# Rework of the last batch's drain in the five-engine attention kernel: tail steps, denominator, constant rows and output projection

A Trainium2 kernel in raw Bass, reviewed for correctness before it was run.

## The reference

~~~python
import numpy as np
import jax
import jax.numpy as jnp
def _softmax(x, axis=-1):
    return jax.nn.softmax(x, axis=axis)
def _gelu(x):
    return jax.nn.gelu(x, approximate=True)
def _silu(x):
    return jax.nn.silu(x)
def _sigmoid(x):
    return jax.nn.sigmoid(x)
def _layernorm(x, axis=-1, eps=1e-05):
    m = jnp.mean(x, axis=axis, keepdims=True)
    v = jnp.var(x, axis=axis, keepdims=True)
    return (x - m) / jnp.sqrt(v + eps)
def _scatter_add(tgt, idx, src, axis=0):
    return tgt.at[idx].add(src)
def _segment_sum(src, seg, n):
    return jax.ops.segment_sum(src, seg, n)
kernel_name = 'mk_cond_resid_d1_seqx_r2_c37050'
def setup_inputs(seed: int=0):
    np.random.seed(seed)
    _w = jnp.asarray
    def _rec_inputs():
        import jax
        import jax.numpy as jnp
        _rk = jax.random.key(seed)
        x = 7.22e-05 + 1 * jax.random.normal(jax.random.fold_in(_rk, 1), (8, 512, 1024), jnp.float32)
        _lenS = 512 - jax.random.randint(jax.random.fold_in(_rk, 7), (8,), 0, max(1, 512 // 4) + 1, jnp.int32)
        _lenS2 = 512 - jax.random.randint(jax.random.fold_in(_rk, 8), (8,), 0, max(1, 512 // 4) + 1, jnp.int32)
        cond_2048 = jax.random.bernoulli(jax.random.fold_in(_rk, 11), 0.5063, (8, 1024)).astype(jnp.float32)
        return (x, cond_2048)
    x, cond_2048 = _rec_inputs()
    def _L0_cond_setup():
        import jax, jax.numpy as jnp
        import numpy as np
        NH = 8
        NEG = -1e+30
        key = jax.random.key(seed)
        k1, k2, k3, k4 = jax.random.split(key, 4)
        B, D, T = (4, 512, 1024)
        x = jax.random.normal(k1, (B, D, T), dtype=jnp.float32)
        mask = jax.random.randint(k2, (B, T), 0, 2).astype(jnp.float32)
        lim = float(np.sqrt(6.0 / (D + D)))
        Wq = jax.random.uniform(k3, (D, D), dtype=jnp.float32, minval=-lim, maxval=lim)
        Wo = jax.random.uniform(k4, (D, D), dtype=jnp.float32, minval=-lim, maxval=lim)
        return {'x': x, 'mask': mask, 'Wq': Wq, 'Wo': Wo}
    _L0_cond_all = _L0_cond_setup()
    _L0_cond_in = {k: v for k, v in _L0_cond_all.items() if k in ('Wq', 'Wo')}
    del _L0_cond_all
    return {'x': x, 'cond_2048': cond_2048, 'L0_cond_Wq': _L0_cond_in['Wq'], 'L0_cond_Wo': _L0_cond_in['Wo']}
def reference(x, cond_2048, L0_cond_Wq, L0_cond_Wo):
    import jax
    import jax.numpy as jnp
    def _L0_cond_ref(x, mask, Wq, Wo):
        import jax, jax.numpy as jnp
        import numpy as np
        NH = 8
        NEG = -1e+30
        B, D, T = x.shape
        dk = D // NH
        scale = 1.0 / jnp.sqrt(jnp.asarray(dk, x.dtype))
        xt = jnp.transpose(x, (0, 2, 1))
        q = xt @ Wq.T
        qh = q.reshape(B, T, NH, dk).transpose(0, 2, 1, 3)
        scores = scale * jnp.einsum('bhqd,bhkd->bhqk', qh, qh)
        cmask = mask[:, None, None, :]
        rmask = mask[:, None, :, None]
        logits = (scores * cmask + (1.0 - cmask) * NEG) * rmask
        attn = jax.nn.softmax(logits, axis=-1)
        ctx = jnp.einsum('bhqk,bhkd->bhqd', attn, qh)
        ctx = ctx.transpose(0, 2, 1, 3).reshape(B, T, D)
        out = ctx @ Wo.T
        return jnp.transpose(out, (0, 2, 1))
    x = x + _L0_cond_ref(x, cond_2048, L0_cond_Wq, L0_cond_Wo)
    return x
_drawn_inputs = setup_inputs
def setup_inputs(seed=0):
    import zlib
    import numpy as np
    out = dict(_drawn_inputs(seed))
    spreads = {}
    factors = {}
    for name, (base, spread) in spreads.items():
        noise = np.random.default_rng([zlib.crc32(name.encode()), seed]).standard_normal(out[name].shape)
        drawn = base * np.exp(spread * noise) if base else spread * noise
        out[name] = jnp.asarray(drawn.astype(out[name].dtype))
    for name, factor in factors.items():
        out[name] = (out[name] * factor).astype(out[name].dtype)
    return out
~~~

## The kernel before

This version passed the check below.

Parts that the change does not touch are left out, as marked.

~~~python
from contextlib import ExitStack
import concourse.bass as bass
from concourse import mybir
F32 = mybir.dt.float32
F32R = mybir.dt.float32r
F16 = mybir.dt.float16
I32 = mybir.dt.int32
ALU = mybir.AluOpType
ACT = mybir.ActivationFunctionType
AX = mybir.AxisListType
P = 128
NB, D, T, NH, DK = 8, 512, 1024, 8, 64
NT = T // P
NC = D // P
NP = NH // 2
NG = NB * NP
SCALE = 1.0 / 8.0
NEG = -1e30
NARROW = 576
SEMS = ["wq", "wo", "mask", "iota", "consts", "counts", "prefix", "ready", "chain",
        "ones", "ones_m", "hot", "first_mm", "first", "wq_hi", "wo_hi", "w_lo", "idx",
        "part_mm", "part", "xbar_mm", "mh", "ml", "qb_mm", "qb", "qh", "ql", "const", "constd", "xadd",
        "xt_mm", "xh", "xl", "q_mm", "km", "off", "pad", "tq", "th", "z", "tl", "tv_mm", "v",
        "mx_mm", "mx", "offq", "tb_mm", "nm", "s_mm", "exp", "acc", "pv", "den_mm",
        "den", "num", "rd", "ctx", "sel", "ctx_hi", "ctx_lo", "y_mm", "y"]
SEMS += [f"{n}{i}" for n in ("a", "m", "nmd") for i in range(4)]
SEMS += [f"pl{i}" for i in range(NB)]
SEMS += [f"x{i}" for i in range(16)] + [f"o{i}" for i in range(16)]
class Eng:
    def __init__(self, engine, met=None):
        self.e = engine
        self.met = dict(met or {})
    def wait_ge(self, sem, value):
        if value > self.met.get(sem.name, 0):
            self.e.wait_ge(sem, value)
            self.met[sem.name] = value
class Plan:
    def __init__(self, nc, sb, stack, tag, width, narrow):
        W = self.W = width
        KT = self.KT = -(-W // P)
        KW = self.KW = KT * P
# ... lines 42 to 46 left out
        WX = 2 * self.HQ
# ... lines 48 to 135 left out
def attention_kernel(nc: bass.Bass, xt: bass.AP, maskp: bass.AP, wqt: bass.AP, wot: bass.AP,
                     wqn: bass.AP, out: bass.AP, narrow: int = NARROW):
    with ExitStack() as ctx:
        def sb(name, shape, dt, stack=ctx):
            return stack.enter_context(nc.sbuf_tensor(name, shape, dt))
        S = {n: ctx.enter_context(nc.semaphore("s_" + n)) for n in SEMS}
        G0 = ctx.enter_context(nc.psum_tensor("G0", [P, 1024], F32))
        G1 = ctx.enter_context(nc.psum_tensor("G1", [P, 1024], F32))
        E = ctx.enter_context(nc.psum_tensor("E", [P, 1024], F32))
        O = ctx.enter_context(nc.psum_tensor("O", [P, 1024], F32))
# ... lines 146 to 149 left out
        order_d = nc.dram_tensor("order", (NB * T, 1), I32, kind="Internal").ap()
# ... lines 151 to 184 left out
        READY, PLACED = 4, 5
# ... lines 186 to 268 left out
        class Pe:
# ... lines 270 to 360 left out
            def mx_last(self, g):
                e, w, c = self.e, self.w, self.c
                R = c.rows[-1]
# ... lines 364 to 374 left out
            def s(self, g, kt, h):
# ... lines 376 to 381 left out
                for f in range(2):
                    if t:
                        w.wait_ge(S["exp"], 2 * t - 1 + f)
                    q0, q1 = f * c.HW, (f + 1) * c.HW
                    e.matmul(E[0:R, 512 * f:512 * f + c.HW], c.plane(i, 1, k0, k1, slice(0, c.KS)),
# ... lines 387 to 390 left out
            def pv(self, g, kt):
                e, w, c = self.e, self.w, self.c
                R = c.keys[kt]
                w.wait_ge(S["exp"], 2 * c.unit(g, kt, 1) + 2)
                w.wait_ge(S["v"], g + 1)
                if R == 65:
                    w.wait_ge(S["pad"], 2 * (g // NP + 1))
                if kt == 0 and g:
                    w.wait_ge(S["den"], g)
                for f in range(2):
                    for h in range(2):
                        ins = e.matmul(O[DK * h:DK * (h + 1), 512 * f:512 * f + c.HW],
                                       c.V[g % c.nV][0:R, kt, DK * h:DK * (h + 1)],
                                       c.p(g, kt, h)[0:R, f * c.HW:(f + 1) * c.HW],
                                       start=kt == 0, stop=kt == c.KT - 1)
                ins.then_inc(S["pv"])
            def den(self, g):
                e, w, c = self.e, self.w, self.c
                w.wait_ge(S["acc"], c.added(g, c.KT - 1, 1))
                w.wait_ge(S["num"], g + 1)
                for f in range(2):
                    for h in range(2):
                        ins = e.matmul(O[DK * h:DK * (h + 1), 512 * f:512 * f + c.HW], ones[:, 0:DK],
                                       c.acc[(2 * g + h) % c.nS][:, f * c.HW:(f + 1) * c.HW], start=True, stop=True)
                ins.then_inc(S["den_mm"])
            def y(self, b, n):
                e, w, c = self.e, self.w, self.c
                kt, i = c.tiles[n], c.y_bank[n]
                w.wait_ge(S["ctx_lo"], NP * (b + 1))
                w.wait_ge(S["w_lo"], 2)
                if c.narrow:
                    w.wait_ge(S["ql"], b + 1)
                self.take(i)
                m = 0
                for p in range(NP):
                    for cc, ww in ((c.ch, wo_h), (c.cl, wo_h), (c.ch, wo_l)):
                        ins = e.matmul(G1[:, 512 * i:512 * i + D], cc[:, p, kt * P:(kt + 1) * P], ww[:, p, :],
                                       start=m == 0, stop=m == 11)
                        m += 1
                ins.then_inc(S["y_mm"])
                self.bank[i] = (S["y"], c.KT * b + n + 1)
        class Act:
            def __init__(self, e, c):
                self.e, self.w, self.c = e, Eng(e), c
            def weights(self):
                e, w = self.e, self.w
                w.wait_ge(S["wq"], 16)
                e.activation(wq_h[:, :, :], wq_f[:, :, :], ACT.Copy).then_inc(S["wq_hi"])
                w.wait_ge(S["wo"], 16)
                e.activation(wo_h[:, :, :], wo_f[:, :, :], ACT.Copy).then_inc(S["wo_hi"])
            def x(self, b, n):
                e, w, c = self.e, self.w, self.c
                kt, i = c.tiles[n], c.x_bank[n]
                R = c.rows[kt]
                w.wait_ge(S["xt_mm"], c.KT * b + n + 1)
                if b:
                    w.wait_ge(S["q_mm"], NP * b)
                    if not c.narrow:
                        w.wait_ge(S["y_mm"], c.KT * b)
                part = G1[:, 512 * i:512 * i + D].rearrange("p (c n) -> p c n", c=NC)[:, :, 0:R]
                e.activation(c.xh[:, :, kt * P:kt * P + R], part, ACT.Copy).then_inc(S["xh"])
            def part(self, b):
                e, w, c = self.e, self.w, self.c
                w.wait_ge(S["part_mm"], b + 1)
                if b:
                    w.wait_ge(S["xbar_mm"], b)
                n = 512 * c.part_bank(b)
                e.activation(c.xsum[:, :], G1[:, n:n + D], ACT.Copy).then_inc(S["part"])
            def mean(self, b):
                e, w, c = self.e, self.w, self.c
# ... lines 461 to 467 left out
            def qbar(self, b):
                e, w, c = self.e, self.w, self.c
                w.wait_ge(S["qb_mm"], b + 1)
                if b > 1:
                    w.wait_ge(S["sel"], 3 * NP * (b - 1))
                e.activation(c.qb[:, b % 2, :, :], G1[:, 0:16].rearrange("p (k n) -> p k n", k=NP),
                             ACT.Copy).then_inc(S["qb"])
            def qb(self, g):
                e, w, c = self.e, self.w, self.c
                b, p = divmod(g, NP)
                w.wait_ge(S["tq"], g + 1)
                if b > 1:
                    w.wait_ge(S["ql"], b - 1)
                e.activation(c.qb[:, b % 2, p, 0:1], c.Tq[g % c.nQ][:, c.W:c.W + 1], ACT.Copy).then_inc(S["qb"])
            def pad(self, b, h):
                e, w, c = self.e, self.w, self.c
                w.wait_ge(S["km"], b + 1)
                if b:
                    w.wait_ge(S["pv"], c.KT * NP * b)
                    w.wait_ge(S["acc"], c.added(NP * b - 1, c.KT - 1, h))
                else:
                    w.wait_ge(S["w_lo"], 2)
                e.activation(c.P4[h][DK:DK + 1, :], c.km[DK:DK + 1, 0:c.W], ACT.Copy, scale=-1.0,
                             bias=1.0).then_inc(S["pad"])
# ... lines 492 to 513 left out
            def th(self, g):
                e, w, c = self.e, self.w, self.c
                w.wait_ge(S["tq"], g + 1)
                if g:
                    w.wait_ge(S["tl"], g)
                    w.wait_ge(S["mx_mm"], c.MU * g)
                    for h in range(2):
                        i = c.buf(g - 1, h)
                        w.wait_ge(S[f"m{i}"], c.loaded(g - 1))
                        w.wait_ge(S[f"a{i}"], 32 * c.fills(g - 1))
                e.activation(c.Th[:, :], c.Tq[g % c.nQ][:, 0:c.W], ACT.Copy).then_inc(S["th"])
            def z(self, g, h):
                e, w, c = self.e, self.w, self.c
                w.wait_ge(S["ones"], 1)
                w.wait_ge(S["tq"], g + 1)
                w.wait_ge(S["mx_mm"], c.MU * g)
                part, r = slice(DK * h, DK * h + DK), h * c.rot
                if r:
                    e.activation(c.Z[h][part, 0:r], c.Tq[g % c.nQ][part, c.W - r:c.W], ACT.Copy)
                e.activation(c.Z[h][part, r:], c.Tq[g % c.nQ][part, 0:c.W - r], ACT.Copy).then_inc(S["z"])
            def nm(self, g):
                e, w, c = self.e, self.w, self.c
                w.wait_ge(S["tb_mm"], g + 1)
                if g >= 2:
                    for h in range(2):
                        w.wait_ge(S[f"nmd{c.buf(g - 2, h)}"], c.nmd * c.fills(g - 2))
                e.activation(c.nm[g % 2][:, :], G0[0:c.MU, 0:P], ACT.Copy, scale=-1.0).then_inc(S["nm"])
            def exp(self, g, kt, h):
                e, w, c = self.e, self.w, self.c
                t, R = c.unit(g, kt, h), c.rows[kt]
                g0, k0, h0 = c.p_before(g, kt, h)
                if g0 >= 0:
                    w.wait_ge(S["pv"], c.KT * g0 + k0 + 1)
                    w.wait_ge(S["acc"], c.added(g0, max(1, k0), h0))
                else:
                    w.wait_ge(S["w_lo"], 2)
                for f in range(2):
                    w.wait_ge(S["s_mm"], 2 * t + 1 + f)
                    e.activation(c.p(g, kt, h)[0:R, f * c.HW:(f + 1) * c.HW], E[0:R, 512 * f:512 * f + c.HW], ACT.Exp,
                                 scale=SCALE).then_inc(S["exp"])
            def num(self, g):
                e, w, c = self.e, self.w, self.c
                w.wait_ge(S["pv"], c.KT * (g + 1))
                if g:
                    w.wait_ge(S["ctx_lo"], g)
                e.activation(c.halves_sb(c.cf), c.halves(O), ACT.Copy).then_inc(S["num"])
            def den(self, g):
                e, w, c = self.e, self.w, self.c
                w.wait_ge(S["den_mm"], g + 1)
                if g and c.narrow:
                    w.wait_ge(S["ctx"], g)
                elif g:
                    w.wait_ge(S["sel"], 3 * g)
                e.activation(c.halves_sb(c.rd), c.halves(O), ACT.Copy).then_inc(S["den"])
            def ctx(self, g):
                e, w, c = self.e, self.w, self.c
                b, p = divmod(g, NP)
                if c.narrow:
                    w.wait_ge(S["ctx"], g + 1)
                else:
                    w.wait_ge(S["sel"], 3 * (g + 1))
                if c.narrow and b:
                    w.wait_ge(S["y_mm"], c.KT * b)
                if not c.narrow:
                    w.wait_ge(S["q_mm"], NP * (b + 1))
                e.activation(c.ch[:, p, 0:c.W], c.cf[:, :], ACT.Copy).then_inc(S["ctx_hi"])
            def const_out(self, b):
                e, w, c = self.e, self.w, self.c
                w.wait_ge(S["const"], b + 1)
                e.dma_start(c.const[0:DK, :], c.const[DK:P, :]).then_inc(S["constd"], 16)
        class Dve:
            def __init__(self, e, c):
                self.e, self.w, self.c = e, Eng(e), c
            def begin(self):
                e, c = self.e, self.c
                for i in () if c.narrow else range(c.nM):
# ... lines 590 to 592 left out
                if c.narrow:
                    e.memset(c.km[:, c.W:], 1.0)
                e.memset(c.mx[:, :, :], 0.0).then_inc(S["ones"])
            def weights(self):
                e, w = self.e, self.w
                w.wait_ge(S["wq_hi"], 1)
                e.tensor_tensor(wq_l[:, :, :], wq_f[:, :, :], wq_h[:, :, :].bitcast(F32),
                                ALU.subtract).then_inc(S["w_lo"])
                w.wait_ge(S["wo_hi"], 1)
                e.tensor_tensor(wo_l[:, :, :], wo_f[:, :, :], wo_h[:, :, :].bitcast(F32),
                                ALU.subtract).then_inc(S["w_lo"])
            def x(self, b, n):
                e, w, c = self.e, self.w, self.c
                kt, i = c.tiles[n], c.x_bank[n]
                R = c.rows[kt]
                w.wait_ge(S["xh"], c.KT * b + n + 1)
                part = G1[:, 512 * i:512 * i + D].rearrange("p (c n) -> p c n", c=NC)[:, :, 0:R]
                e.tensor_tensor(c.xl[:, :, kt * P:kt * P + R], part, c.xh[:, :, kt * P:kt * P + R].bitcast(F32),
                                ALU.subtract).then_inc(S["xl"])
            def km(self, b):
                e, w, c = self.e, self.w, self.c
                if c.narrow and b:
                    w.wait_ge(S["pad"], 2 * b)
                    w.wait_ge(S["offq"], b)
                e.tensor_scalar(c.km[:, 0:c.W], row16[:, 0:c.W], cnt[:, b:b + 1], None, ALU.is_lt).then_inc(S["km"])
            def off(self, b):
# ... lines 619 to 622 left out
                e.tensor_scalar(c.off[:, :], row16[0:1, 0:c.W], live[:, b:b + 1], NEG, ALU.is_ge,
                                ALU.mult).then_inc(S["off"])
            def tq(self, g):
                e, w, c = self.e, self.w, self.c
# ... lines 627 to 634 left out
                e.tensor_tensor(c.halves_sb(c.Tq[g % c.nQ]), c.halves_q(G1), c.halves_sb(c.km),
                                ALU.mult).then_inc(S["tq"])
            def v(self, g):
                e, w, c = self.e, self.w, self.c
                v, full = c.V[g % c.nV], c.W // P
                w.wait_ge(S["tv_mm"], g + 1)
                if g >= c.nV:
                    w.wait_ge(S["pv"], c.KT * (g - c.nV + 1))
                ins = e.tensor_copy(v[:, 0:full, :], G1[:, 0:full * P].rearrange("p (t n) -> p t n", n=P))
                if full < c.KT:
                    ins = e.tensor_copy(v[0:c.keys[full], full, :], G1[0:c.keys[full], full * P:c.KW])
                ins.then_inc(S["v"])
            def ql(self, b):
                e, w, c = self.e, self.w, self.c
                w.wait_ge(S["qh"], b + 1)
                e.tensor_tensor(c.cl[:, :, c.W:c.KW], c.qb[:, b % 2, :, 0:1].to_broadcast([P, NP, c.KW - c.W]),
                                c.ch[:, :, c.W:c.KW].bitcast(F32), ALU.subtract).then_inc(S["ql"])
            def tl(self, g):
                e, w, c = self.e, self.w, self.c
# ... lines 654 to 659 left out
                e.tensor_tensor(c.Tl[:, :], c.Tq[g % c.nQ][:, 0:c.W], c.Th[:, :].bitcast(F32),
                                ALU.subtract).then_inc(S["tl"])
            def mx(self, g, kt, h):
                e, w, c = self.e, self.w, self.c
                u, R = 2 * kt + h, c.rows[kt]
                w.wait_ge(S["mx_mm"], c.MU * g + u + 1)
                w.wait_ge(S["ones"], 1)
                if g >= 2 and u == 0:
                    w.wait_ge(S["tb_mm"], g - 1)
                k = h * (c.KT - 1 if c.narrow else c.KT) + kt
                e.reduce_max(c.mx[0:R, g % 2, k:k + 1], c.halves(G0)[0:R], AX.XY).then_inc(S["mx"])
            def mx_last(self, g):
                e, w, c = self.e, self.w, self.c
                R = 2 * c.rows[-1]
                w.wait_ge(S["mx_mm"], c.MU * (g + 1))
                e.reduce_max(c.mx[0:R, g % 2, c.MU - 1:c.MU], c.halves(G0)[0:R], AX.XY).then_inc(S["mx"])
            def rd(self, g, i):
                e, w, c = self.e, self.w, self.c
                n = c.W // 8
                w.wait_ge(S["den"], g + 1)
                e.reciprocal(c.rd[:, i * n:(i + 1) * n], c.rd[:, i * n:(i + 1) * n]).then_inc(S["rd"])
            def ctx(self, g):
                e, w, c = self.e, self.w, self.c
                w.wait_ge(S["rd"], 8 * (g + 1))
                w.wait_ge(S["num"], g + 1)
                e.tensor_tensor(c.cf[:, :], c.cf[:, :], c.rd[:, :], ALU.mult).then_inc(S["ctx"])
            def ctx_lo(self, g):
                e, w, c = self.e, self.w, self.c
                p = g % NP
                w.wait_ge(S["ctx_hi"], g + 1)
                e.tensor_tensor(c.cl[:, p, 0:c.W], c.cf[:, :], c.ch[:, p, 0:c.W].bitcast(F32),
                                ALU.subtract).then_inc(S["ctx_lo"])
            def sel(self, g):
                e, w, c = self.e, self.w, self.c
                b, p = divmod(g, NP)
                w.wait_ge(S["ctx"], g + 1)
                w.wait_ge(S["qb"], b + 1)
                e.tensor_tensor(c.cf[:, :], c.cf[:, :], c.km[:, :], ALU.mult).then_inc(S["sel"])
                e.tensor_scalar(c.rd[:, :], c.km[:, :], -1.0, 1.0, ALU.mult, ALU.add).then_inc(S["sel"])
                w.wait_ge(S["sel"], 3 * g + 2)
                e.scalar_tensor_tensor(out=c.cf[:, :], in0=c.rd[:, :], scalar=c.qb[:, b % 2, p, 0:1], in1=c.cf[:, :],
                                       op0=ALU.mult, op1=ALU.add).then_inc(S["sel"])
            def ml(self, b):
                e, w, c = self.e, self.w, self.c
                w.wait_ge(S["mh"], b + 1)
                e.scalar_tensor_tensor(out=c.ml, in0=G1[:, 512:528].rearrange("p (k n) -> p k n", k=NC),
                                       scalar=1.0 / (32 * T), in1=c.mh.bitcast(F32), op0=ALU.mult,
                                       op1=ALU.subtract).then_inc(S["ml"])
            def y(self, b, n):
                e, w, c = self.e, self.w, self.c
                kt, i = c.tiles[n], c.y_bank[n]
                x = c.xs[c.slot(b, kt)]
                w.wait_ge(S["y_mm"], c.KT * b + n + 1)
                if n == 0 and c.narrow:
                    w.wait_ge(S["const"], b + 1)
                    w.wait_ge(S[f"x{c.slot(b, kt)}"], 16 * c.use(b, kt))
                e.tensor_tensor(x[:, :], G1[:, 512 * i:512 * i + D], x[:, :], ALU.add).then_inc(S["y"])
        class Pool:
            def __init__(self, e, c):
# ... lines 719 to 736 left out
                if n > 1:
                    w.wait_ge(S[f"o{s}"], 16 * (n - 1))
                e.indirect_dma_start(
                    out=c.xs[s][:, :], out_offset=None, in_=xt,
                    in_offset=bass.IndirectOffsetOnAxis(ap=idx[:, b, kt:kt + 1], axis=0)).then_inc(S[f"x{s}"], 16)
            def store(self, b, kt):
                e, w, c = self.e, self.w, self.c
                s = c.slot(b, kt)
                if kt < c.KT:
                    w.wait_ge(S["y"], c.KT * b + c.tiles.index(kt) + 1)
                else:
                    w.wait_ge(S["xadd"], len(c.last) * b + kt - c.KT + 1)
                e.indirect_dma_start(
                    out=out, out_offset=bass.IndirectOffsetOnAxis(ap=idx[:, b, kt:kt + 1], axis=0),
                    in_=c.xs[s][:, :], in_offset=None).then_inc(S[f"o{s}"], 16)
            def xadd(self, b, kt):
                e, w, c = self.e, self.w, self.c
                x = c.xs[c.slot(b, kt)]
                w.wait_ge(S["const"], b + 1)
                w.wait_ge(S["constd"], 16 * (b + 1))
                w.wait_ge(S[f"x{c.slot(b, kt)}"], 16 * c.use(b, kt))
                e.tensor_tensor(x[:, :], x[:, :], c.const[:, :], ALU.add).then_inc(S["xadd"])
            def acc(self, g, kt, h):
                e, w, c = self.e, self.w, self.c
                t, R, a = c.unit(g, kt, h), c.keys[kt], c.acc[(2 * g + h) % c.nS]
                w.wait_ge(S["exp"], 2 * t + 2)
                if R == 65:
                    w.wait_ge(S["pad"], 2 * (g // NP) + h + 1)
                if kt == 1:
                    if 2 * g >= c.nS:
                        w.wait_ge(S["den_mm"], g - c.nS // 2 + 1)
                    before = c.p(g, 0, h)
                else:
                    w.wait_ge(S["acc"], c.added(g, kt - 1, h))
                    before = a
                e.tensor_tensor(a[0:R, :], c.p(g, kt, h)[0:R, :], before[0:R, :], ALU.add).then_inc(S["acc"])
            def end(self):
                c = self.c
                for b in (NB - 2, NB - 1):
                    for kt in range(NT):
                        self.w.wait_ge(S[f"o{c.slot(b, kt)}"], 16 * c.use(b, kt))
        class Sp:
            def __init__(self, e, c):
                self.e, self.w, self.c = e, Eng(e), c
            def idx(self, b):
                self.w.wait_ge(S[f"pl{b}"], 16 * NT)
                self.e.dma_start(idx[:, b, :], order_d[b * T:(b + 1) * T, 0:1].rearrange(
                    "(p t) o -> p (t o)", p=P)).then_inc(S["idx"], 16)
            def nm(self, g, h):
                e, w, c = self.e, self.w, self.c
                i = c.buf(g, h)
                w.wait_ge(S["nm"], g + 1)
                w.wait_ge(S["ones_m" if c.narrow else "ones"], 1)
                if g >= c.nM // 2:
                    w.wait_ge(S["s_mm"], 2 * c.unit(g - c.nM // 2, c.KT - 1, h) + 2)
                K, R = c.MU // 2, c.rows[-1]
                e.dma_start(c.plane(i, 2, 0, K * P, slice(DK, DK + 1)).bitcast(F32),
                            c.nm[g % 2][h * K:(h + 1) * K, :].bitcast(F32)).then_inc(S[f"nmd{i}"], 16)
                if c.narrow:
                    e.dma_start(c.plane(i, 2, K * P, c.W, slice(DK, DK + 1)).bitcast(F32),
                                c.nm[g % 2][c.MU - 1:c.MU, h * R:(h + 1) * R].bitcast(F32)).then_inc(S[f"nmd{i}"], 16)
            def load(self, g, h):
                e, w, c = self.e, self.w, self.c
# ... lines 800 to 803 left out
                w.wait_ge(S["th"], g + 1)
                w.wait_ge(S["ones_m" if c.narrow else "ones"], 1)
                if g0 >= 0:
                    w.wait_ge(S["s_mm"], 2 * c.unit(g0, c.KT - 1, h) + 2)
                e.dma_start(c.planes(i, slice(0, DK)).bitcast(F32),
                            hi[:, None, :].to_broadcast([DK, 3, c.W])).then_inc(S[f"m{i}"], 16)
                e.dma_start(c.A[i][DK:P, :].bitcast(F32), hi).then_inc(S[f"a{i}"], 16)
                w.wait_ge(S["tl"], g + 1)
                e.dma_start(c.plane(i, 0, 0, c.W, slice(DK, P)).bitcast(F32), lo).then_inc(S[f"m{i}"], 16)
                e.dma_start(c.A[i][0:DK, :].bitcast(F32), lo).then_inc(S[f"a{i}"], 16)
                if not c.narrow or g % NP < 2:
                    w.wait_ge(S["off"], g // NP + 1)
                    e.dma_start(c.plane(i, 1, 0, c.W, slice(DK + 1, DK + 2)).bitcast(F32),
                                c.off[:, :]).then_inc(S[f"m{i}"], 16)
                if c.narrow and g % NP < 2:
                    w.wait_ge(S["offq"], g // NP + 1)
                    e.dma_start(c.plane(i, 2, 0, c.W, slice(DK + 2, DK + 3)).bitcast(F32),
                                c.offq[:, :]).then_inc(S[f"m{i}"], 16)
        STEPS = range(-2, NG + 2)
        Q_PARTS = {0: (0, (0, 1)), 2: (0, (2, 3)), 3: (1, (0, 1)), 5: (1, (2, 3))}
        Q_LATE = {2: (0, (0, 1)), 3: (0, (2, 3)), 4: (1, (0, 1)), 5: (1, (2, 3))}
        PV_PARTS = {6: (0, 1), 8: (2, 3), 1: (4,)}
        DEN_AT, Z_AT, V_AT = 4, (7, 9), 8
        CTX_AT = (1, 0, 2, 1)
        MX_EARLY = {9: 0, 6: 7, 7: 8}
        MX_MID = {5: 6}
        MX_LATE = {0: 1, 1: 2, 2: 3, 3: 4, 4: 5}
        Y_PARTS = {(1, 1): (0, 1, 2, 3, 4)}
        RD_PARTS = {5: (0,), 6: (1, 2), 7: (3, 4, 5), 8: (6, 7)}
        X_PARTS = {(1, 9): (0, 1), (2, 0): (2, 3), (2, 1): (4,)}
        X_FIRST = {0: (0, 1, 2), 1: (3, 4)}
        def here(g):
            return 0 <= g < NG
        def batch(b):
            return 0 <= b < NB
        def mx_units(g, j, parts):
            if parts is not MX_MID and g % NP == 2 and j < 2:
                parts = MX_LATE if parts is MX_EARLY else MX_EARLY
            g += 2 if j == 9 else 1
# ... lines 843 to 868 left out
        def pe_narrow(e):
            u = Pe(e, pn)
            for g in STEPS:
                for j in range(10):
# ... lines 873 to 883 left out
                        u.q(g + 2, half, parts[:1])
                    for k in mx_units(g, j, MX_MID):
                        mx(u, *k)
                    for half, parts in q_part(g, j):
                        u.q(g + 2, half, parts[1:])
                    if j == 7 and here(g + 2):
                        u.tv(g + 2)
                    if j == 8 and here(g + 1):
                        u.tb(g + 1)
                    for k in pv_units(g, j):
                        u.pv(*k)
                    if j == DEN_AT and here(g - 1):
                        u.den(g - 1)
                    if g > -2:
                        for x in x_units(g, j):
                            u.x(*x)
                        for b in mean_steps(g, j)[0]:
                            u.part(b)
                        for b in mean_steps(g, j)[1]:
                            u.mean(b)
                    for y in y_units(g, j):
                        u.y(*y)
                    for k in mx_units(g, j, MX_LATE):
                        mx(u, *k)
                    if here(g):
                        u.s(g, j // 2, j % 2)
        def act_narrow(e):
            u = Act(e, pn)
            u.weights()
            u.offq(0)
            for g in STEPS:
                b, p = divmod(g, NP)
                for j in range(10):
                    if j == DEN_AT + 1 and here(g - 1):
                        u.den(g - 1)
                    if p == 0 and batch(b) and j in (5, 6):
# ... lines 920 to 925 left out
                        u.th(g + 1)
                    if j == 8 and here(g + 1):
                        u.nm(g + 1)
                    if j == Z_AT[1] and here(g + 2):
                        u.z(g + 2, 1)
                    if j == CTX_AT[p] and here(g - 2):
                        u.ctx(g - 2)
                    if j == DEN_AT - 1 and here(g - 1):
                        u.num(g - 1)
                    for x in x_units(g, j):
                        u.x(*x)
                    for m_ in mean_steps(g, j)[0]:
                        u.part(m_)
                    for m_ in mean_steps(g, j)[1]:
                        u.mean(m_)
                    for y in y_units(g, j):
                        if y[1] == 0:
                            u.const(y[0])
                            u.const_out(y[0])
                    if p == 2 and batch(b) and j == 9:
                        u.qh(b)
                    if p == 2 and b >= 0 and batch(b + 1) and j == 5:
                        u.offq(b + 1)
                    if here(g):
                        u.exp(g, j // 2, j % 2)
        def dve_narrow(e):
            u = Dve(e, pn)
            u.begin()
            u.weights()
            u.km(0)
            u.off(0)
            for g in STEPS:
                b, p = divmod(g, NP)
                for j in range(10):
                    for k in mx_units(g, j, MX_EARLY):
# ... lines 961 to 970 left out
                        u.y(*y)
                    for k in mx_units(g, j, MX_LATE):
                        mx(u, *k)
                    if j == CTX_AT[p] and here(g - 2):
                        u.ctx_lo(g - 2)
                    if j == V_AT and here(g + 2):
                        u.v(g + 2)
                    if j == 5 and here(g + 2):
                        u.tq(g + 2)
                    for i in RD_PARTS.get(j, ()) if here(g - 1) else ():
                        u.rd(g - 1, i)
                    if j == 2 and here(g + 1):
                        u.tl(g + 1)
                    if p == 1 and b >= 0 and batch(b + 1) and j == 8:
                        u.km(b + 1)
                    if p == 2 and b >= 0 and batch(b + 1) and j == 8:
                        u.off(b + 1)
                    if p == 3 and batch(b) and j == 0:
                        u.ql(b)
        def pool_narrow(e):
            u = Pool(e, pn)
            u.begin()
            for n in range(5):
                u.gather(0, pn.tiles[n])
            for kt in range(5, NT):
                u.gather(0, kt)
            for tt in range(NT):
                u.order(1, tt)
            for g in STEPS:
                b, p = divmod(g, NP)
                for j in range(10):
                    if here(g) and j >= 2:
                        u.acc(g, j // 2, j % 2)
                    after, before = p == 1 and batch(b - 1), p == 1 and b >= 0 and batch(b + 1)
                    for n in range(5) if j == 1 else ():
                        if after:
                            u.store(b - 1, pn.tiles[n])
                        if after and 1 <= n <= 3:
                            u.xadd(b - 1, 4 + n)
                            u.store(b - 1, 4 + n)
                        if before and n >= 2:
                            u.gather(b + 1, pn.tiles[n - 2])
                    if before and j in (2, 3):
                        u.gather(b + 1, pn.tiles[j + 1])
                    if before and j in (4, 5, 6):
                        u.gather(b + 1, j + 1)
                    if p == 2 and b >= 0 and batch(b + 2) and j >= 6:
                        u.order(b + 2, j - 6)
                    if p == 3 and b >= 0 and batch(b + 2) and j in (0, 2, 4, 6):
                        u.order(b + 2, 4 + j // 2)
            u.end()
        def sp_narrow(e):
            u = Sp(e, pn)
            u.idx(1)
            for g in STEPS:
                b, p = divmod(g, NP)
                if p == 0 and b > 0 and batch(b + 1):
                    u.idx(b + 1)
                for h in range(2):
                    if here(g + 1):
                        u.nm(g + 1, h)
                for h in range(2):
                    if here(g + 2):
                        u.load(g + 2, h)
        def pe_wide(e):
            u = Pe(e, pw)
            for b in range(NB):
                u.part(b)
                u.mean(b)
                u.qbar(b)
                for kt in range(NT):
                    u.x(b, kt)
                for p in range(NP):
                    u.q(NP * b + p, 0)
# ... lines 1045 to 1101 left out
        def pool_wide(e):
# ... lines 1103 to 1105 left out
                    u.order(b, tt)
                for kt in range(NT):
                    u.gather(b, kt)
                for g in range(NP * b, NP * b + NP):
                    for kt in range(1, NT):
                        u.acc(g, kt, 0)
                        u.acc(g, kt, 1)
                for n in range(NT):
                    u.store(b, pw.tiles[n])
            u.end()
        def sp_wide(e):
            u = Sp(e, pw)
            for b in range(NB):
                u.idx(b)
                for g in range(NP * b, NP * b + NP):
                    u.load(g, 0)
                    u.load(g, 1)
                    u.nm(g, 0)
                    u.nm(g, 1)
        block = ctx.enter_context(nc.Block())
        @block.tensor
        def _(e):
            pe_prepare(e)
            e.wait_ge(S["ready"], READY)
            n = e.value_load(flag[0:1, 0:1])
            with e.If(n < narrow + 1):
                pe_narrow(e)
            with e.Else():
                pe_wide(e)
# ... lines 1135 to 1147 left out
            with e.If(n < narrow + 1):
                dve_narrow(e)
            with e.Else():
                dve_wide(e)
        @block.gpsimd
        def _(e):
            pool_prepare(e)
            e.wait_ge(S["ready"], READY)
            n = e.value_load(flag[0:1, 0:1])
            with e.If(n < narrow + 1):
                pool_narrow(e)
            with e.Else():
                pool_wide(e)
        @block.sync
        def _(e):
            sp_prepare(e)
            e.wait_ge(S["ready"], READY)
            n = e.value_load(flag[0:1, 0:1])
            with e.If(n < narrow + 1):
                sp_narrow(e)
            with e.Else():
                sp_wide(e)
def kernel(**inputs):
# ... lines 1171 to 1186 left out
    args = [nc.dram_tensor(n, a.shape, _mybir.dt.from_np(a.dtype), kind="ExternalInput").ap()
            for n, a in arrays.items()]
    args.append(nc.dram_tensor("out", (NB * T, D), _mybir.dt.float32, kind="ExternalOutput").ap())
# ... lines 1190 to 1194 left out
~~~

## The change

The change shortens the pipeline drain by ending the step loop at the last group and writing its tail out by hand. The constant row of the last batch is computed early into G0. The last denominator goes to G1 without the final pool addition, and the last output projection is split by pair and tile over G0 and E so that normalisation, split, matmul and store overlap tile by tile. The final waits for the stores move from Pool to SP, and the Pool branch is swapped so that the narrow body comes second.

~~~diff
--- before.py
+++ after.py
@@ -21,9 +21,9 @@
         "ones", "ones_m", "hot", "first_mm", "first", "wq_hi", "wo_hi", "w_lo", "idx",
         "part_mm", "part", "xbar_mm", "mh", "ml", "qb_mm", "qb", "qh", "ql", "const", "constd", "xadd",
         "xt_mm", "xh", "xl", "q_mm", "km", "off", "pad", "tq", "th", "z", "tl", "tv_mm", "v",
         "mx_mm", "mx", "offq", "tb_mm", "nm", "s_mm", "exp", "acc", "pv", "den_mm",
-        "den", "num", "rd", "ctx", "sel", "ctx_hi", "ctx_lo", "y_mm", "y"]
+        "den", "num", "rd", "ctx", "sel", "const_mm", "ctx_hi", "ctx_lo", "y_mm", "y"]
 SEMS += [f"{n}{i}" for n in ("a", "m", "nmd") for i in range(4)]
 SEMS += [f"pl{i}" for i in range(NB)]
 SEMS += [f"x{i}" for i in range(16)] + [f"o{i}" for i in range(16)]
 class Eng:
@@ -428,8 +428,54 @@
                                        start=m == 0, stop=m == 11)
                         m += 1
                 ins.then_inc(S["y_mm"])
                 self.bank[i] = (S["y"], c.KT * b + n + 1)
+            def const_last(self, b):
+                e, w, c = self.e, self.w, self.c
+                w.wait_ge(S["ql"], b + 1)
+                w.wait_ge(S["w_lo"], 2)
+                w.wait_ge(S["nm"], NG)
+                m = 0
+                for p in range(NP):
+                    for cc, ww in ((c.ch, wo_h), (c.cl, wo_h), (c.ch, wo_l)):
+                        ins = e.matmul(G0[:, 0:D], cc[:, p, c.KW - P:c.KW], ww[:, p, :], start=m == 0, stop=m == 11)
+                        m += 1
+                ins.then_inc(S["const_mm"])
+            def y_last(self, kt, pairs):
+                e, w, c = self.e, self.w, self.c
+                b, (ps, i) = NB - 1, ((G0, 0), (G0, 1), (E, 0), (E, 1), (G0, 0))[kt]
+                if kt == 0:
+                    w.wait_ge(S["const"], NB)
+                if kt in (2, 3):
+                    w.wait_ge(S["exp"], 2 * c.U * NG)
+                if kt == 4:
+                    w.wait_ge(S["y"], c.KT * b + 1)
+                for p in pairs:
+                    w.wait_ge(S["ctx_lo"], NP * b + p + 1 + (kt if p == NP - 1 else 0))
+                    for n, (cc, ww) in enumerate(((c.ch, wo_h), (c.cl, wo_h), (c.ch, wo_l))):
+                        ins = e.matmul(ps[:, 512 * i:512 * i + D], cc[:, p, kt * P:(kt + 1) * P], ww[:, p, :],
+                                       start=p == 0 and n == 0, stop=p == NP - 1 and n == 2)
+                if NP - 1 in pairs:
+                    ins.then_inc(S["y_mm"])
+            def den_last(self, last):
+                e, w, c = self.e, self.w, self.c
+                g = NG - 1
+                if last:
+                    w.wait_ge(S["exp"], 2 * c.U * NG)
+                    w.wait_ge(S["pad"], 2 * NB)
+                else:
+                    w.wait_ge(S["acc"], c.added(g, c.KT - 2, 1))
+                    self.take(0)
+                    self.take(1)
+                for f in range(2):
+                    for h in range(2):
+                        part, cols = G1[DK * h:DK * (h + 1), 512 * f:512 * f + c.HW], slice(f * c.HW, (f + 1) * c.HW)
+                        if last:
+                            ins = e.matmul(part, ones[0:DK + 1, 0:DK], c.P4[h][0:DK + 1, cols], start=False, stop=True)
+                        else:
+                            e.matmul(part, ones[:, 0:DK], c.acc[(2 * g + h) % c.nS][:, cols], start=True, stop=False)
+                if last:
+                    ins.then_inc(S["den_mm"])
         class Act:
             def __init__(self, e, c):
                 self.e, self.w, self.c = e, Eng(e), c
             def weights(self):
@@ -576,8 +622,20 @@
                     w.wait_ge(S["y_mm"], c.KT * b)
                 if not c.narrow:
                     w.wait_ge(S["q_mm"], NP * (b + 1))
                 e.activation(c.ch[:, p, 0:c.W], c.cf[:, :], ACT.Copy).then_inc(S["ctx_hi"])
+            def const_last(self, b):
+                e, w, c = self.e, self.w, self.c
+                w.wait_ge(S["const_mm"], 1)
+                w.wait_ge(S["constd"], 16 * b)
+                w.wait_ge(S["xadd"], len(c.last) * b)
+                e.activation(c.const[DK:P, :], G0[DK:P, 0:D], ACT.Copy).then_inc(S["const"])
+            def ctx_last(self, kt):
+                e, w, c = self.e, self.w, self.c
+                lo, hi = kt * P, min(c.W, kt * P + P)
+                w.wait_ge(S["ctx"], NG + kt)
+                w.wait_ge(S["y_mm"], c.KT * (NB - 1))
+                e.activation(c.ch[:, NP - 1, lo:hi], c.cf[:, lo:hi], ACT.Copy).then_inc(S["ctx_hi"])
             def const_out(self, b):
                 e, w, c = self.e, self.w, self.c
                 w.wait_ge(S["const"], b + 1)
                 e.dma_start(c.const[0:DK, :], c.const[DK:P, :]).then_inc(S["constd"], 16)
@@ -688,8 +746,37 @@
                 p = g % NP
                 w.wait_ge(S["ctx_hi"], g + 1)
                 e.tensor_tensor(c.cl[:, p, 0:c.W], c.cf[:, :], c.ch[:, p, 0:c.W].bitcast(F32),
                                 ALU.subtract).then_inc(S["ctx_lo"])
+            def rd_last(self, kt):
+                e, w, c = self.e, self.w, self.c
+                lo, hi = kt * P, min(c.W, kt * P + P)
+                w.wait_ge(S["den_mm"], NG)
+                for f in range(2):
+                    n0, n1 = max(lo, f * c.HW), min(hi, (f + 1) * c.HW)
+                    if n0 < n1:
+                        q = 512 * f - f * c.HW
+                        ins = e.reciprocal(c.rd[:, n0:n1], G1[:, q + n0:q + n1])
+                ins.then_inc(S["rd"])
+            def ctx_last(self, kt):
+                e, w, c = self.e, self.w, self.c
+                lo, hi = kt * P, min(c.W, kt * P + P)
+                w.wait_ge(S["rd"], 8 * (NG - 1) + kt + 1)
+                w.wait_ge(S["num"], NG)
+                e.tensor_tensor(c.cf[:, lo:hi], c.cf[:, lo:hi], c.rd[:, lo:hi], ALU.mult).then_inc(S["ctx"])
+            def ctx_lo_last(self, kt):
+                e, w, c = self.e, self.w, self.c
+                lo, hi = kt * P, min(c.W, kt * P + P)
+                w.wait_ge(S["ctx_hi"], NG + kt)
+                e.tensor_tensor(c.cl[:, NP - 1, lo:hi], c.cf[:, lo:hi], c.ch[:, NP - 1, lo:hi].bitcast(F32),
+                                ALU.subtract).then_inc(S["ctx_lo"])
+            def y_last(self, kt):
+                e, w, c = self.e, self.w, self.c
+                b, (ps, i) = NB - 1, ((G0, 0), (G0, 1), (E, 0), (E, 1), (G0, 0))[kt]
+                x = c.xs[c.slot(b, kt)]
+                w.wait_ge(S["y_mm"], c.KT * b + kt + 1)
+                w.wait_ge(S[f"x{c.slot(b, kt)}"], 16 * c.use(b, kt))
+                e.tensor_tensor(x[:, :], ps[:, 512 * i:512 * i + D], x[:, :], ALU.add).then_inc(S["y"])
             def sel(self, g):
                 e, w, c = self.e, self.w, self.c
                 b, p = divmod(g, NP)
                 w.wait_ge(S["ctx"], g + 1)
@@ -742,9 +829,9 @@
             def store(self, b, kt):
                 e, w, c = self.e, self.w, self.c
                 s = c.slot(b, kt)
                 if kt < c.KT:
-                    w.wait_ge(S["y"], c.KT * b + c.tiles.index(kt) + 1)
+                    w.wait_ge(S["y"], c.KT * b + (kt if c.narrow and b == NB - 1 else c.tiles.index(kt)) + 1)
                 else:
                     w.wait_ge(S["xadd"], len(c.last) * b + kt - c.KT + 1)
                 e.indirect_dma_start(
                     out=out, out_offset=bass.IndirectOffsetOnAxis(ap=idx[:, b, kt:kt + 1], axis=0),
@@ -769,13 +856,8 @@
                 else:
                     w.wait_ge(S["acc"], c.added(g, kt - 1, h))
                     before = a
                 e.tensor_tensor(a[0:R, :], c.p(g, kt, h)[0:R, :], before[0:R, :], ALU.add).then_inc(S["acc"])
-            def end(self):
-                c = self.c
-                for b in (NB - 2, NB - 1):
-                    for kt in range(NT):
-                        self.w.wait_ge(S[f"o{c.slot(b, kt)}"], 16 * c.use(b, kt))
         class Sp:
             def __init__(self, e, c):
                 self.e, self.w, self.c = e, Eng(e), c
             def idx(self, b):
@@ -818,9 +900,14 @@
                 if c.narrow and g % NP < 2:
                     w.wait_ge(S["offq"], g // NP + 1)
                     e.dma_start(c.plane(i, 2, 0, c.W, slice(DK + 2, DK + 3)).bitcast(F32),
                                 c.offq[:, :]).then_inc(S[f"m{i}"], 16)
-        STEPS = range(-2, NG + 2)
+            def end(self):
+                c = self.c
+                for b in (NB - 2, NB - 1):
+                    for kt in range(NT):
+                        self.w.wait_ge(S[f"o{c.slot(b, kt)}"], 16 * c.use(b, kt))
+        STEPS, LAST = range(-2, NG), NG - 1
         Q_PARTS = {0: (0, (0, 1)), 2: (0, (2, 3)), 3: (1, (0, 1)), 5: (1, (2, 3))}
         Q_LATE = {2: (0, (0, 1)), 3: (0, (2, 3)), 4: (1, (0, 1)), 5: (1, (2, 3))}
         PV_PARTS = {6: (0, 1), 8: (2, 3), 1: (4,)}
         DEN_AT, Z_AT, V_AT = 4, (7, 9), 8
@@ -829,8 +916,9 @@
         MX_MID = {5: 6}
         MX_LATE = {0: 1, 1: 2, 2: 3, 3: 4, 4: 5}
         Y_PARTS = {(1, 1): (0, 1, 2, 3, 4)}
         RD_PARTS = {5: (0,), 6: (1, 2), 7: (3, 4, 5), 8: (6, 7)}
+        RD_LAST = {5: (0, 1, 2), 6: (3, 4, 5), 7: (6, 7)}
         X_PARTS = {(1, 9): (0, 1), (2, 0): (2, 3), (2, 1): (4,)}
         X_FIRST = {0: (0, 1, 2), 1: (3, 4)}
         def here(g):
             return 0 <= g < NG
@@ -889,8 +977,12 @@
                     if j == 7 and here(g + 2):
                         u.tv(g + 2)
                     if j == 8 and here(g + 1):
                         u.tb(g + 1)
+                    if g == LAST and j == 2:
+                        u.const_last(b)
+                    if g == LAST and j in (3, 5):
+                        u.y_last(j // 2 - 1, (0, 1))
                     for k in pv_units(g, j):
                         u.pv(*k)
                     if j == DEN_AT and here(g - 1):
                         u.den(g - 1)
@@ -906,8 +998,21 @@
                     for k in mx_units(g, j, MX_LATE):
                         mx(u, *k)
                     if here(g):
                         u.s(g, j // 2, j % 2)
+            u.y_last(0, (2,))
+            u.y_last(1, (2,))
+            u.den_last(False)
+            u.pv(LAST, pn.KT - 1)
+            u.den_last(True)
+            u.y_last(2, (0, 1, 2))
+            u.y_last(0, (3,))
+            u.y_last(3, (0, 1, 2))
+            u.y_last(1, (3,))
+            u.y_last(2, (3,))
+            u.y_last(4, (0, 1, 2))
+            u.y_last(3, (3,))
+            u.y_last(4, (3,))
         def act_narrow(e):
             u = Act(e, pn)
             u.weights()
             u.offq(0)
@@ -931,8 +1036,13 @@
                     if j == CTX_AT[p] and here(g - 2):
                         u.ctx(g - 2)
                     if j == DEN_AT - 1 and here(g - 1):
                         u.num(g - 1)
+                    if g == LAST and j == 8:
+                        u.ctx(g - 1)
+                    if g == LAST and j == 3:
+                        u.const_last(b)
+                        u.const_out(b)
                     for x in x_units(g, j):
                         u.x(*x)
                     for m_ in mean_steps(g, j)[0]:
                         u.part(m_)
@@ -947,8 +1057,11 @@
                     if p == 2 and b >= 0 and batch(b + 1) and j == 5:
                         u.offq(b + 1)
                     if here(g):
                         u.exp(g, j // 2, j % 2)
+            u.num(LAST)
+            for kt in range(pn.KT):
+                u.ctx_last(kt)
         def dve_narrow(e):
             u = Dve(e, pn)
             u.begin()
             u.weights()
@@ -976,18 +1089,42 @@
                     if j == V_AT and here(g + 2):
                         u.v(g + 2)
                     if j == 5 and here(g + 2):
                         u.tq(g + 2)
-                    for i in RD_PARTS.get(j, ()) if here(g - 1) else ():
+                    for i in (RD_LAST if g == LAST else RD_PARTS).get(j, ()) if here(g - 1) else ():
                         u.rd(g - 1, i)
+                    if g == LAST and j == 7:
+                        u.ctx(g - 1)
+                    if g == LAST and j == 8:
+                        u.ctx_lo(g - 1)
                     if j == 2 and here(g + 1):
                         u.tl(g + 1)
                     if p == 1 and b >= 0 and batch(b + 1) and j == 8:
                         u.km(b + 1)
                     if p == 2 and b >= 0 and batch(b + 1) and j == 8:
                         u.off(b + 1)
                     if p == 3 and batch(b) and j == 0:
                         u.ql(b)
+            u.rd_last(0)
+            u.ctx_last(0)
+            u.rd_last(1)
+            u.ctx_lo_last(0)
+            u.ctx_last(1)
+            u.rd_last(2)
+            u.ctx_lo_last(1)
+            u.ctx_last(2)
+            u.y_last(0)
+            u.rd_last(3)
+            u.ctx_lo_last(2)
+            u.ctx_last(3)
+            u.y_last(1)
+            u.rd_last(4)
+            u.ctx_lo_last(3)
+            u.ctx_last(4)
+            u.y_last(2)
+            u.ctx_lo_last(4)
+            u.y_last(3)
+            u.y_last(4)
         def pool_narrow(e):
             u = Pool(e, pn)
             u.begin()
             for n in range(5):
@@ -998,9 +1135,9 @@
                 u.order(1, tt)
             for g in STEPS:
                 b, p = divmod(g, NP)
                 for j in range(10):
-                    if here(g) and j >= 2:
+                    if here(g) and 2 <= j < (8 if g == LAST else 10):
                         u.acc(g, j // 2, j % 2)
                     after, before = p == 1 and batch(b - 1), p == 1 and b >= 0 and batch(b + 1)
                     for n in range(5) if j == 1 else ():
                         if after:
@@ -1017,9 +1154,13 @@
                     if p == 2 and b >= 0 and batch(b + 2) and j >= 6:
                         u.order(b + 2, j - 6)
                     if p == 3 and b >= 0 and batch(b + 2) and j in (0, 2, 4, 6):
                         u.order(b + 2, 4 + j // 2)
-            u.end()
+            for kt in pn.last:
+                u.xadd(NB - 1, kt)
+                u.store(NB - 1, kt)
+            for kt in range(pn.KT):
+                u.store(NB - 1, kt)
         def sp_narrow(e):
             u = Sp(e, pn)
             u.idx(1)
             for g in STEPS:
@@ -1031,8 +1172,9 @@
                         u.nm(g + 1, h)
                 for h in range(2):
                     if here(g + 2):
                         u.load(g + 2, h)
+            u.end()
         def pe_wide(e):
             u = Pe(e, pw)
             for b in range(NB):
                 u.part(b)
@@ -1111,9 +1253,8 @@
                         u.acc(g, kt, 0)
                         u.acc(g, kt, 1)
                 for n in range(NT):
                     u.store(b, pw.tiles[n])
-            u.end()
         def sp_wide(e):
             u = Sp(e, pw)
             for b in range(NB):
                 u.idx(b)
@@ -1121,8 +1262,9 @@
                     u.load(g, 0)
                     u.load(g, 1)
                     u.nm(g, 0)
                     u.nm(g, 1)
+            u.end()
         block = ctx.enter_context(nc.Block())
         @block.tensor
         def _(e):
             pe_prepare(e)
@@ -1153,12 +1295,12 @@
         def _(e):
             pool_prepare(e)
             e.wait_ge(S["ready"], READY)
             n = e.value_load(flag[0:1, 0:1])
-            with e.If(n < narrow + 1):
+            with e.If(n > narrow):
+                pool_wide(e)
+            with e.Else():
                 pool_narrow(e)
-            with e.Else():
-                pool_wide(e)
         @block.sync
         def _(e):
             sp_prepare(e)
             e.wait_ge(S["ready"], READY)
~~~

## The check

The check is the build for the chip, then a run in the instruction-level simulator with its race detector on. The run must end, and the outputs must be finite and agree with the reference within bounds. The ways it can end:

A. it passes
B. a data race: two accesses to the same memory (SBUF, PSUM or DRAM) that nothing orders, a PSUM bank conflict among them
C. a semaphore race: a wait that different increments can meet, or an increment or clear that is not ordered with a wait and can change what the wait sees
D. deadlock or hang: instructions wait on each other for ever, whether the build finds the cycle, the simulator stops, or the run times out
E. NaN or inf turns up in an output or on the way
F. wrong values: finite, but they differ from the reference by more than the check allows
G. a read of memory that was never written or still holds another tile's data, or an access out of bounds
H. the build refuses the kernel: no space, an operand or instruction that the hardware rules do not allow, or a check of the builder such as low-precision accumulation
I. the chip stops the program with an error

## The review, before the run

Numbers for the narrow path: W=576, KT=5, KW=640, NG=32, LAST=31 (b=7, p=3).

**Least trusted: PE `const_last` at step 31, j=2.** It needs only columns 576:640, the qbar columns, but it reads `cc[:, p, c.KW - P:c.KW]`, which is columns 512:640, from `ch` and `cl` for all four p. Columns 512:576 are ordinary context columns. ACT writes them with `c.ch[:, p, 0:c.W]` and DVE with `c.cl[:, p, 0:c.W]`. The method waits on `ql` 8, `w_lo` 2 and `nm` 32, and never on `ctx_lo`. By pair:
- p=0: ACT `ctx(28)` runs at step 30, j=2. PE has since waited for every exp of group 30 in `pv(30, 4)`. DVE `ctx_lo(28)` precedes `ql(7)`. Ordered.
- p=2: `ctx(30)` runs at j=8 and depends on `den_mm` 31, which PE raises at j=4 after `const_last`. Ordered.
- p=3: the old data is long finished. `ctx_last` follows ACT's own wait on `const_mm`. Ordered.
- p=1: `CTX_AT[3]` is 1, so ACT `ctx(29)` and DVE `ctx_lo(29)` run at step 31, j=1. PE's newest ACT knowledge is from `s(31,0,1)`, whose wait `2 * t - 1 + f` covers `exp(31,0,0)`, an ACT j=0 instruction. ACT issues `ctx(29)` after that. `exp(31,0,1)`, which would cover it, is awaited only by `s(31,1,0)`, after `const_last`. On DVE, `ql(7)` is at j=0, before `ctx_lo(29)`. The other direction is open too: `ctx(29)` waits only on `ctx` 30 and `y_mm` 35.

So PE's read of `ch[:, 1, 512:576]` and ACT's write of it are unordered, and so are PE's read of `cl[:, 1, 512:576]` and DVE's write. The two run close together in time. `y_last(0, (0, 1))` does wait for `ctx_lo` 30, but one step later. The damaged values reach only G0 rows 0:63, which ACT does not copy (`G0[DK:P, 0:D]`). The output would therefore stay right while the accesses still race.

**Closed suspicions**
- G0 bank 0: `nm` 32 closes the old reader. ACT's constant copy is closed by `const` 8 before `y_last(0)`. Tile 4's reuse waits for `y` 36.
- E banks: `y_last(2)` and `y_last(3)` wait for all exps.
- G1: `take(0)` and `take(1)` precede the `start=True` matmuls. PE writes only G0 and E after `den_last(True)`.
- Denominator: acc holds kt 0..3, and `P4[h][0:65]` adds tile 4 and the pad row. The two h halves lie in different quadrants, so `start=True` clears nothing of the other half. The Trainium skill's PSUM page gives that rule.
- `rd_last` columns: kt=2 splits at 288 into `G1[:, 256:288]` and `G1[:, 512:608]`; kt=4 reads `G1[:, 736:800]`. Both are right.
- Counts: `rd` is 248 then +1 per tile; `ctx` 31 then 32..36; `ctx_hi` and `ctx_lo` likewise; `y_mm` and `y` 35 then 36..40 in tile order, which `store` now expects.
- `const`: waits on `constd` 112 and `xadd` 21 protect the old rows. Pool's `xadd` waits for `const` 8 and `constd` 128.
- Deadlock: PE's y order 0, 1, 2, 3, 4 matches DVE's. Each `ctx_lo_last(kt)` comes before the y that needs it. PE's wait for `const` at j=3 needs `s(31,1,0)`, already issued.
- Reuse of `cf` and `rd`: `num(31)` waits for `ctx_lo` 31. `rd_last` follows DVE's wait on `ctx_hi` 31, which implies `ctx(30)` is complete.
- The store waits moved to SP cover the same `o` semaphores on both paths.

**Not visible:** the definition of `c.U`, the dtypes of `ones`, acc and P4 (mixed in one accumulation group), support for `n > narrow`, and where DVE calls `ctx(g - 2)`.

Chances: A 15%, B 74%, C 1%, D 3%, E 1%, F 2%, G 1%, H 2%, I 1%.

Forecast: B.

## The result

The version failed with a data race.

~~~text
RaceCondition: Single-core race (core 0)
READ(n_ctx_h) without proper synchronization with prior op WRITE(n_ctx_h) which is Activation instruction #1008, but this READ is only synchronized with Activation instructions through #1007.
Prior Instruction I-17230 : ACT Activation wait:S[s_ctx]>=30 out=[dt.float32r@n_ctx_h_set+640:[[2560, 128], [1, 576]]] in=[dt.float32@n_cf_set:[[576, 128], [1, 576]], 0, 1, 0] func=ActivationFunctionType.Copy  update:S[s_ctx_hi]++1
Current Instruction I-5869 :  PE Matmult out=[dt.float32@G0_set:[[1024, 128], [1, 512]]] in=[dt.float32r@wo_h_set+512:[[2048, 128], [1, 512]], dt.float32r@n_ctx_h_set+1152:[[2560, 128], [1, 128]]] start_tensor_calc=False stop_tensor_calc=False tile_size=(128, 128) tile_position=(0, 0) 
~~~

## The repair

A later version passed the same check. Against the failing version:

~~~diff
--- before.py
+++ after.py
@@ -428,18 +428,19 @@
                                        start=m == 0, stop=m == 11)
                         m += 1
                 ins.then_inc(S["y_mm"])
                 self.bank[i] = (S["y"], c.KT * b + n + 1)
             def const_last(self, b):
                 e, w, c = self.e, self.w, self.c
                 w.wait_ge(S["ql"], b + 1)
                 w.wait_ge(S["w_lo"], 2)
                 w.wait_ge(S["nm"], NG)
+                w.wait_ge(S["ctx_lo"], NP * b + 2)
                 m = 0
                 for p in range(NP):
                     for cc, ww in ((c.ch, wo_h), (c.cl, wo_h), (c.ch, wo_l)):
                         ins = e.matmul(G0[:, 0:D], cc[:, p, c.KW - P:c.KW], ww[:, p, :], start=m == 0, stop=m == 11)
                         m += 1
                 ins.then_inc(S["const_mm"])
             def y_last(self, kt, pairs):
                 e, w, c = self.e, self.w, self.c
                 b, (ps, i) = NB - 1, ((G0, 0), (G0, 1), (E, 0), (E, 1), (G0, 0))[kt]
~~~

## Why

**Fault.** PE's new `const_last` reads a piece of the context that another engine may still be writing. It needs the qbar columns 576:640 but reads `cc[:, p, c.KW - P:c.KW]`, columns 512:640, for all four p. Columns 512:576 are ordinary context columns. ACT writes them in `e.activation(c.ch[:, p, 0:c.W], ...)` and DVE in `ctx_lo`. The method waits for `ql`, `w_lo` and `nm`, but not for `ctx_lo`. The ordinary `y`, whose tile `kt=4` has the same columns, does wait for `S["ctx_lo"], NP * (b + 1)`. The new path dropped that wait.

**Matching the message.**
- The write is `n_ctx_h_set+640`, 576 columns wide. With 640 columns per p, this is p=1, columns 0:576. Its wait `s_ctx>=30` is `g + 1` for g=29, so it is ACT's `ctx(29)`.
- The read is `n_ctx_h_set+1152`, 128 columns. 1152 = 640 + 512, so it is p=1, columns 512:640. `wo_h_set+512` is p=1 of `wo_h`, and the output is G0 with start and stop both false. This is the fourth matmul of `const_last`. `y_last(4, (0, 1, 2))` has a matmul with the same operands, but it comes after PE's wait for `ctx_lo` 30.
- The overlap is columns 512:576 of p=1.

**Order of events.** `CTX_AT[3]` is 1, so ACT runs `ctx(29)` at step 31, j=1, before `exp(31, 0, 1)`. PE calls `const_last` at step 31, j=2. In the printed PE lines, the wait that reaches furthest along ACT's stream is in `s(31, 0, 1)`, `2 * t - 1 + f`, which reaches only both halves of the preceding unit's exp. That exp is issued at the end of ACT's j=0. `ctx(29)` comes after it, which agrees with the tool's "only synchronized with Activation instructions through #1007" when the write is #1008. `ql` 8 does not help: DVE issues `ql(7)` at j=0, before `ctx_lo(29)` at j=1. Nothing holds the write back either, since `ctx(29)` waits for `ctx` 30 and `y_mm` 35, not for `const_mm`.

**Repair.** Its one line, `w.wait_ge(S["ctx_lo"], NP * b + 2)`, is 4·7 + 2 = 30 for b=7. `ctx_lo` rises once per group up to this point, so 30 means `ctx_lo(29)` is done. `ctx_lo(29)` itself waits for `ctx_hi` 30, which `ctx(29)` raises. One wait therefore orders both the `ch` write by ACT and the `cl` write by DVE before PE's reads. This is a real ordering, not a silencing of the check.

The wait does not close a cycle, since that version passed. `y_last(0, (0, 1))` asks for the same count one step later, and `Eng.met` then skips it there, so the wait has in effect moved from j=3 to j=2.

The wait can stop at 30 because p=2 and p=3 are protected the other way. `ctx(30)` depends on `den_mm` 31, which PE raises at j=4, after `const_last`. `ctx_last` follows ACT's wait for `const_mm`.

The rest of the change, such as the G1 denominator, the tile-by-tile tail, the moved store waits and the swapped Pool branch, is untouched by the repair and was not the cause.

**Not settled.** The tool stopped at the first race, so the matching `cl` race between PE and DVE is read from the code only. Some PE, ACT and DVE lines are left out, so tying #1007 to a named exp is consistent with the numbers but not printed. Reading only columns 576:640 might also remove the overlap; not run.

## On a chip

The engines run unordered without a semaphore, as the Trainium skill's architecture overview says, so the overlap can occur on a chip. By the code it should do no harm to the output: columns 512:576 of the stationary operand feed only G0 rows 0:63, ACT copies only `G0[DK:P, 0:D]`, and `y_last(0, ...)` later overwrites the bank with `start=True`. No chip run is shown.

## The review in hindsight

The review found the fault and forecast B. The deciding step was to take the read range `c.KW - P:c.KW` as 512:640 rather than as the qbar columns alone, then to ask for each p which wait orders it against the context write. For p=1 it noted that ACT issues `ctx(29)` at j=1, before `exp(31,0,1)`, while PE's newest wait covers only the exp issued before it. It also showed the opposite direction open by listing what `ctx(29)` waits for. The tool named exactly that p, buffer and pair of engines.

It also reasoned that the damaged rows are never copied, and so chose a race over wrong values. The `cl` race it claimed beside the `ch` race was not reported by the tool, which stops at the first, but the code supports it. No real flaw shows.

## What to carry to other kernels

When a computation is moved earlier in a pipeline, list the waits of the code it used to share and check which of them the new copy lost. Compare the full range an instruction reads, not only the part whose result is used: columns whose products are thrown away still count as a read. Work out the ordering for each slice separately, because one slice can be ordered by an earlier wait, another by a later dependency, and the one between by nothing.
